# A change to a kernel

A Trainium2 kernel in raw Bass. Each change is traced through the code before it is run; then its result is given, and at the end why.

## The inputs

From the reference program:

~~~python
kernel_name = 'mk_hybrid_d2_jaxref_r8_23c462'
~~~

The reference program's inputs, by name, type and shape:

~~~text
L0_attn_a_x: float32 [8, 512, 128]
L0_attn_a_Wq: float32 [128, 64]
L0_attn_a_Wk: float32 [128, 64]
L0_attn_a_Wv: float32 [128, 128]
L0_attn_a_Wgk1: float32 [128, 16]
L0_attn_a_Wgk2: float32 [16, 64]
L0_attn_a_bgk2: float32 [64]
L0_attn_a_Wg: float32 [128, 128]
L0_attn_a_gnw: float32 [8]
L0_attn_a_Wo: float32 [128, 128]
L0_attn_b_q_w: float32 [128, 128]
L0_attn_b_q_b: float32 [128]
L0_attn_b_k_w: float32 [128, 128]
L0_attn_b_k_b: float32 [128]
L0_attn_b_v_w: float32 [128, 128]
L0_attn_b_v_b: float32 [128]
L0_attn_b_out_w: float32 [128, 128]
L0_attn_b_out_b: float32 [128]
L0_attn_b_proj: float32 [32, 8]
L0_attn_b_gamma: float32 [128]
L0_attn_b_beta: float32 [128]
L0_ffn_W1: float32 [512, 128]
L0_ffn_W2: float32 [128, 512]
L0_ffn_ln_g: float32 [128]
L0_ffn_ln_b: float32 [128]
L0_ffn_router_W: float32 [64, 128]
L0_ffn_router_b: float32 [64]
L0_ffn_raw_U: float32 [64, 128]
L0_ffn_raw_V: float32 [64, 128]
L0_ffn_gamma: float32 [1, 1, 128]
L1_attn_a_Wq: float32 [256, 128]
L1_attn_a_Wk: float32 [256, 128]
L1_attn_a_Wv: float32 [1024, 128]
L1_attn_a_Wo: float32 [128, 1024]
L1_attn_b_norm_w: float32 [128]
L1_attn_b_in_proj_w: float32 [772, 128]
L1_attn_b_conv_w: float32 [512, 4]
L1_attn_b_conv_b: float32 [512]
L1_attn_b_dt_bias: float32 [4]
L1_attn_b_A_log: float32 [4]
L1_attn_b_D: float32 [4]
L1_attn_b_gnorm_w: float32 [256]
L1_attn_b_out_proj_w: float32 [128, 256]
L1_ffn_wq: float32 [128, 128]
L1_ffn_wk: float32 [128, 128]
L1_ffn_wv: float32 [128, 128]
L1_ffn_wo: float32 [128, 128]
L1_ffn_w_router: float32 [128, 8]
L1_ffn_wg: float32 [8, 128, 384]
L1_ffn_wu: float32 [8, 128, 384]
L1_ffn_wd: float32 [8, 384, 128]
L1_ffn_g1: float32 [128]
L1_ffn_g2: float32 [128]
~~~

## The kernel

This version passes the check below. Parts that the changes do not touch are left out, as marked.

~~~python
from contextlib import ExitStack
import concourse.bass as bass
from concourse import mybir
import numpy as np
F32 = mybir.dt.float32
BF16 = mybir.dt.bfloat16
ALU = mybir.AluOpType
ACT = mybir.ActivationFunctionType
AX = mybir.AxisListType.X
P = 128
SEQS, SEQ_LEN, DIM = 8, 512, 128
TILES = SEQ_LEN // P
HEADS = 16
STAGES = "gla ffn favor ffn taylor moe ssd moe"
class Steps:
    def __init__(self, eng, sem, s, per):
        self.eng, self.sem, self.s, self.per, self.n = eng, sem, s, per, 0
    def __call__(self, ins):
        ins.then_inc(self.sem, 1)
        self.n += 1
        self.eng.wait_ge(self.sem, self.s * self.per + self.n)
    def end(self):
        assert self.n == self.per, (self.n, self.per)
# ... lines 24 to 27 left out
def parameter_blocks(i):
# ... lines 29 to 63 left out
    for n in "qk":
        weight, bias = b.pop(f"favor_{n}_w").reshape(P, 2, 1, 64), f(f"L0_attn_b_{n}_b").reshape(2, 1, 64)
# ... lines 66 to 119 left out
def placed(blocks):
    at, out, groups = 0, {}, {}
    for group, starts in GROUPS.items():
        first = at
# ... lines 124 to 131 left out
def carry_wait(nc, spare):
    return nc.vector.tensor_copy(spare[:, 0:1], spare[:, 1:2])
# ... lines 134 to 138 left out
class Norm:
    def __init__(self, nc, ctx, k, name, eps, rms=False):
        sb = lambda n, shape: ctx.enter_context(nc.sbuf_tensor(f"{name}_{n}", shape, F32))
        sem = lambda n: k.semaphore(ctx, f"{name}_{n}")
# ... lines 143 to 145 left out
        self.dve_step, self.act_step = sem("dve_step"), sem("act_step")
# ... lines 147 to 149 left out
        self.step = Steps(dve, self.dve_step, s, per)
# ... lines 151 to 169 left out
        nc, step = self.nc, self.step
# ... lines 171 to 183 left out
        last = nc.tensor.transpose(bank[:, t * P:(t + 1) * P], r, ident)
    return last
class InputNorm:
    def __init__(self, nc, ctx, k, name, eps, second_eps=None, source=None, rms=False):
        sb = lambda n, shape: ctx.enter_context(nc.sbuf_tensor(f"{name}_{n}", shape, F32))
        sem = lambda n: k.semaphore(ctx, f"{name}_{n}")
# ... lines 190 to 204 left out
        step, ready = self.step, phase * len(self.eps)
# ... lines 206 to 246 left out
def gla_stage(nc, k, n_stage):
    with ExitStack() as ctx:
        sb = lambda name, shape: ctx.enter_context(nc.sbuf_tensor("gla_" + name, shape, F32))
        sem = lambda name: k.semaphore(ctx, "gla_" + name)
# ... lines 251 to 259 left out
        dve_step, act_step, gate_step, out_taken = (sem(n) for n in ("dve_step", "act_step", "gate_step", "out_taken"))
# ... lines 261 to 267 left out
        po, pg, pm, py = p_tile[0]
        pxT, pz = p_tile[1][0:2]
        w = k.w
        with nc.Block() as block:
            @block.vector
            def _(dve):
# ... lines 274 to 279 left out
                def sequence(s, more):
                    step = Steps(dve, dve_step, s, 2)
                    xs = k.x[:, bass.ds(s * TILES, TILES), :]
# ... lines 283 to 332 left out
                def sequence(s, more):
                    step = Steps(act, act_step, s, 2)
                    for t in range(TILES):
                        act.wait_ge(kvq_done, s * TILES + t + 1)
                        if t >= 2:
                            act.wait_ge(kv_ready, s * TILES + t - 1)
                        nc.scalar.copy(val[:, t % 2, :], p_tile[t % 2][1][:, :]).then_inc(val_ready, 1)
                    act.wait_ge(o_done, s + 1)
                    nc.scalar.activation(osq[:, :], po[:, :], ACT.Square).then_inc(osq_ready, 1)
                    if more:
                        turn_rows(s + 1)
                    act.wait_ge(ms_done, s + 1)
                    step(nc.scalar.activation(olog[:, :], pm[:, :], ACT.Ln, bias=k.const(1e-5)))
                    nc.scalar.activation(orstd[:, :], olog[:, :], ACT.Exp, scale=-0.5).then_inc(orstd_ready, 1)
                    if more:
                        low_rank(s + 1)
                    act.wait_ge(g_done, s + 1)
                    step(nc.scalar.activation(gsil[:, :], pg[:, :], ACT.Silu))
                    nc.scalar.copy(gsil[:, :], gsil[:, :]).then_inc(gsil_ready, 1)
                    if more:
                        decays(s + 1)
                    step.end()
# ... lines 355 to 411 left out
def ffn_stage(nc, k, n_stage):
    NB = 64
    LOG1P = log1p_series()
    with ExitStack() as ctx:
        sb = lambda name, shape: ctx.enter_context(nc.sbuf_tensor(f"ffn{n_stage}_{name}", shape, F32))
        sem = lambda name: k.semaphore(ctx, f"ffn{n_stage}_{name}")
# ... lines 418 to 425 left out
        total, total_tanh, factor = sb("total", [P, TILES]), sb("total_tanh", [P, TILES]), sb("factor", [P, TILES])
        hz, hzT = sb("hz", [P, TILES, P]), sb("hzT", [NB, 512])
        hidden = sb("hidden", [P, 4, 512])
        chain_step, dve_step, act_step, out_taken = (sem(n) for n in ("chain_step", "dve_step", "act_step", "out_taken"))
        norms_ready, inv_guess, unit_ready = sem("norms_ready"), sem("inv_guess"), sem("unit_ready")
        xinT_done, xinT_ready, ynT_done, yT_ready = (sem(n) for n in ("xinT_done", "xinT_ready", "ynT_done", "yT_ready"))
        logits_done, logits_ready, u_ready, total_ready, tanh_ready, latent_done = (
            sem(n) for n in ("logits_done", "logits_ready", "u_ready", "total_ready", "tanh_ready", "latent_done"))
        hz_ready, hzT_done, hzT_ready, hidden_done, hidden_ready, out_done = (
            sem(n) for n in ("hz_ready", "hzT_done", "hzT_ready", "hidden_done", "hidden_ready", "out_done"))
        pxT, pyT, pr, pz, ph0, ph1, plat, py = k.banks
        latent = plat[:, 0:TILES * NB].rearrange("p (t n) -> p t n", n=NB)
        router_out = pr[:, 0:TILES * NB].rearrange("p (t n) -> p t n", n=NB)
        with nc.Block() as block:
            @block.vector
            def _(dve):
# ... lines 442 to 477 left out
                def sequence(s, more):
                    step = Steps(dve, dve_step, s, 5)
                    if more:
                        normalise(s + 1)
                    dve.wait_ge(total_ready, s + 1)
                    step(nc.vector.tensor_scalar(factor[:, :], total[:, :], 1e-6, None, ALU.add))
                    step(nc.vector.reciprocal(factor[:, :], factor[:, :]))
                    dve.wait_ge(tanh_ready, s + 1)
                    step(nc.vector.tensor_tensor(factor[:, :], factor[:, :], total_tanh[:, :], ALU.mult))
                    step(nc.vector.tensor_tensor(rest[:, :, :], rest[:, :, :], factor[:, :].unsqueeze(2).broadcast_to([P, TILES, NB]), ALU.mult))
                    dve.wait_ge(latent_done, s + 1)
                    nc.vector.tensor_tensor(hz[:, :, 0:NB], latent, rest[:, :, :], ALU.mult).then_inc(hz_ready, 1)
                    if more:
                        route(s + 1)
                    dve.wait_ge(out_done, s + 1)
                    xs = k.x[:, bass.ds(s * TILES, TILES), :]
                    step(nc.vector.tensor_tensor(xs, xs, py[:, :].rearrange("p (t d) -> p t d", d=P), ALU.add))
                    carry_wait(nc, k.spare).then_inc(out_taken, 1)
                    step.end()
# ... lines 497 to 499 left out
                carry_wait(nc, k.spare).then_inc(out_taken, 1)
# ... lines 501 to 504 left out
            def _(act):
# ... lines 506 to 515 left out
                def turn_rows(s):
                    act.wait_ge(ynT_done, s + 1)
                    nc.scalar.activation(yT[:, :], pyT[:, :], ACT.Identity, scale=w("ffn_ln_g"), bias=w("ffn_ln_b")).then_inc(yT_ready, 1)
# ... lines 519 to 530 left out
                def sequence(s, more):
                    act.wait_ge(total_ready, s + 1)
                    nc.scalar.activation(total_tanh[:, :], total[:, :], ACT.Tanh).then_inc(tanh_ready, 1)
                    if more:
                        turn_rows(s + 1)
                    act.wait_ge(hzT_done, s + 1)
                    nc.scalar.activation(hzT[:, :], pz[0:NB, :], ACT.Identity, scale=unit_scale[:, :]).then_inc(hzT_ready, 1)
                    if more:
                        exp_and_gelu(s + 1)
# ... lines 540 to 546 left out
            def _(pe):
# ... lines 548 to 568 left out
                def sequence(s, more):
                    if more:
                        route(s + 1)
                    pe.wait_ge(hz_ready, s + 1)
                    transpose_tiles(nc, pe, pz, lambda t: hz[:, t, :], w("ident")).then_inc(hzT_done, 1)
                    if more:
                        latents(s + 1)
                    pe.wait_ge(hidden_ready, s * 4 + 4)
                    pe.wait_ge(hzT_ready, s + 1)
                    pe.wait_ge(out_taken, s + 1)
                    for t in range(TILES):
                        c = slice(t * P, (t + 1) * P)
                        for m in range(4):
                            mm(py[:, c], hidden[:, m, c], w("ffn_w2")[:, m * P:(m + 1) * P], start=(m == 0), stop=False)
                        last = mm(py[:, c], hzT[:, c], v_gamma[:, :], start=False, stop=True)
                    last.then_inc(out_done, 1)
                    if more:
                        hidden_layer(s + 1)
# ... lines 587 to 592 left out
def favor_stage(nc, k, n_stage):
    M, D, VW = 32, 8, 16
    GROUP = 4
    ROWS = (0, 2, 1, 3)
    UNITS = 3 * TILES
    SCALE = D ** -0.5
    with ExitStack() as ctx:
        sb = lambda name, shape: ctx.enter_context(nc.sbuf_tensor("favor_" + name, shape, F32))
        sem = lambda name: k.semaphore(ctx, "favor_" + name)
# ... lines 602 to 610 left out
        weights = sb("weights", [P, 2, TILES, 512])
# ... lines 612 to 614 left out
        dve_step, set_up, pool_set_up, xin_ready = sem("dve_step"), sem("set_up"), sem("pool_set_up"), sem("xin_ready")
        xnT_done, xnT_ready, qk_done, v_done, v_ready, qk_ready = (
            sem(n) for n in ("xnT_done", "xnT_ready", "qk_done", "v_done", "v_ready", "qk_ready"))
        feat_done, feat_ready, score_done, weight_ready, added_done, state_ready, sum_done, sum_ready = (
            sem(n) for n in ("feat_done", "feat_ready", "score_done", "weight_ready", "added_done", "state_ready", "sum_done", "sum_ready"))
        den_done, attn_ready, out_done, out_read, res_ready = (
            sem(n) for n in ("den_done", "attn_ready", "out_done", "out_read", "res_ready"))
# ... lines 622 to 624 left out
        p_den, p_out = p_sum, p_sum[0]
        with nc.Block() as block:
            @block.gpsimd
            def _(pool):
                nc.gpsimd.memset(vals[:, :, :], 0.0).then_inc(pool_set_up, 1)
                pool.wait_ge(pool_set_up, 1)
                nc.gpsimd.memset(vals[:, :, VW + D:VW + D + 1], 1.0).then_inc(set_up, 1)
            @block.vector
            def _(dve):
# ... lines 634 to 638 left out
                def values(s):
                    dve.wait_ge(v_done, s + 1)
                    nc.vector.tensor_tensor(vals[:, :, VW:VW + D].rearrange("p (t h) d -> p t h d", h=HEADS),
                                            p_v[:, :].rearrange("p (t h d) -> p t h d", h=HEADS, d=D),
                                            w("favor_v_b").rearrange("p (h d) -> p h d", d=D).unsqueeze(1).broadcast_to([P, TILES, HEADS, D]),
                                            ALU.add).then_inc(v_ready, 1)
                def sequence(s, more):
                    step = Steps(dve, dve_step, s, 7)
                    for c in range(TILES):
                        if c >= 2:
                            dve.wait_ge(sum_done, s * TILES + c - 1)
                        for n, r in enumerate(ROWS):
                            dve.wait_ge(score_done, (s * TILES + c) * GROUP + r + 1)
                            nc.vector.tensor_tensor(weights[:, c % 2, r, :].rearrange("p (g i) -> p g i", i=P),
                                                    p_feat[r][:, :].rearrange("p (g i) -> p g i", i=P),
                                                    w("causal").unsqueeze(1).broadcast_to([P, TILES, P]), ALU.mult).then_inc(weight_ready, 1)
                        if c < TILES - 1:
                            dve.wait_ge(added_done, s * (TILES - 1) + c + 1)
                            own = w("favor_own").unsqueeze(1).broadcast_to([P, TILES, GROUP * VW])
                            add = p_add[:, 0:TILES * GROUP * VW].rearrange("p (g v) -> p g v", v=GROUP * VW)
                            if c == 0:
                                nc.vector.tensor_tensor(state[:, 1, :, :], add, own, ALU.mult).then_inc(state_ready, 1)
                            else:
                                step(nc.vector.tensor_tensor(added[:, :, :], add, own, ALU.mult))
                                dve.wait_ge(state_ready, s * (TILES - 1) + c)
                                nc.vector.tensor_tensor(state[:, (c + 1) % 2, :, :], state[:, c % 2, :, :], added[:, :, :], ALU.add).then_inc(state_ready, 1)
                        if c == 1 and more:
                            outer.scale(s + 1, lambda t: xn[:, t, :])
                    for n in range(2):
                        dve.wait_ge(den_done, s * 2 + n + 1)
# ... lines 669 to 674 left out
                    dve.wait_ge(out_done, s + 1)
                    step(nc.vector.tensor_tensor(res[:, :, :], p_out[:, :].rearrange("p (t d) -> p t d", d=P), xin[:, :, :], ALU.add))
                    nc.vector.tensor_tensor(res[:, :, :], res[:, :, :], w("favor_out_b").unsqueeze(1).broadcast_to([P, TILES, P]),
                                            ALU.add).then_inc(res_ready, 1)
                    carry_wait(nc, k.spare).then_inc(out_read, 1)
# ... lines 680 to 685 left out
                    xs = k.x[:, bass.ds(s * TILES, TILES), :]
# ... lines 687 to 691 left out
                carry_wait(nc, k.spare).then_inc(out_read, 1)
# ... lines 693 to 696 left out
            def _(act):
# ... lines 698 to 704 left out
                def queries_and_keys(s):
                    for n in range(4):
                        out, bank = (q, kk)[n // 2], p_qk[n % 2]
                        act.wait_ge(qk_done, s * 4 + n + 1)
                        for rows, func in ((slice(0, 64), ACT.Identity), (slice(64, P), ACT.Square)):
                            nc.scalar.activation(out[rows, n % 2, :], bank[rows, :], func, scale=SCALE,
                                                 bias=biases[rows, n // 2, n % 2:n % 2 + 1]).then_inc(qk_ready, 1)
                def features(s):
                    for n in range(UNITS):
# ... lines 714 to 719 left out
                        elif n % 2 == 1:
# ... lines 721 to 728 left out
                def sequence(s, more):
                    if more:
                        turn_rows(s + 1)
                    for n in range(2):
                        act.wait_ge(sum_done, (s + 1) * TILES)
                        nc.scalar.copy(attn[:, n, :], p_sum[n][:, :]).then_inc(sum_ready, 1)
                    if more:
                        queries_and_keys(s + 1)
                        features(s + 1)
                    post.first_guess(act, s)
                with act.Fori(0, SEQS - 1) as s:
# ... lines 740 to 742 left out
            def _(pe):
# ... lines 744 to 761 left out
                def features(s, first, last):
                    for n in range(first, last):
# ... lines 764 to 775 left out
                def sequence(s, more):
                    def scores(c):
# ... lines 778 to 780 left out
                        else:
                            pe.wait_ge(weight_ready, (s * TILES + c) * GROUP)
                        for g in range(TILES):
                            for r in range(GROUP):
# ... lines 785 to 788 left out
                    def add_chunk(c):
# ... lines 790 to 793 left out
                        for g in range(TILES):
                            n = c * HEADS + g * GROUP
                            last = mm(p_add[:, g * GROUP * VW:(g + 1) * GROUP * VW], kf_tok[:, c, g * P:(g + 1) * P],
                                      vals[:, n:n + GROUP, VW:2 * VW], start=True, stop=True)
                        last.then_inc(added_done, 1)
                    def sums(c):
# ... lines 800 to 809 left out
                        for e in range(2):
                            pe.wait_ge(weight_ready, (s * TILES + c) * GROUP + 2 * e + 2)
                            for n in range(2):
                                for quarter in range(4):
                                    g, r = 2 * n + quarter // 2, quarter % 2 * 2 + e
                                    first = c == 0 and e == 0
                                    last = mm(p_sum[n][quarter * M:(quarter + 1) * M, tokens],
                                              vals[:, c * HEADS + g * GROUP + r, (1 - e) * VW:(3 - e) * VW],
                                              weights[:, c % 2, r, g * P:(g + 1) * P],
                                              start=first, stop=first, skip_group_check=not first)
                        last.then_inc(sum_done, 1)
                    scores(0)
                    for c in range(TILES):
# ... lines 823 to 825 left out
                        elif more:
                            turn_rows(s + 1)
                        sums(c)
                    if more:
                        project_qk(s + 1)
                    for n in range(2):
                        pe.wait_ge(sum_ready, s * 2 + n + 1)
                        mm(p_den[n][:, :], w("favor_den"), attn[:, n, :], start=True, stop=True).then_inc(den_done, 1)
# ... lines 834 to 837 left out
                    for t in range(TILES):
                        for n in range(2):
                            last = mm(p_out[:, t * P:(t + 1) * P], attn[:, n, t * P:(t + 1) * P], w("favor_out_rows")[:, n * P:(n + 1) * P],
                                      start=(n == 0), stop=(n == 1))
                    last.then_inc(out_done, 1)
# ... lines 843 to 848 left out
                with pe.Fori(0, SEQS - 1) as s:
                    sequence(s, True)
                sequence(SEQS - 1, False)
def taylor_stage(nc, k, n_stage):
    D, HALF = 64, 32
    C = 32.0 ** -0.5
    QUADS, GROUP = HEADS // 4, 4
    SQUARES, UNITS = 6, 2
    STEPS = (((0, 0),), ((1, 0), (3, 384)), ((2, 0),))
    USED, FLAT = (512, 512, 256), (0, 512, 1024)
    with ExitStack() as ctx:
        sb = lambda name, shape: ctx.enter_context(nc.sbuf_tensor("taylor_" + name, shape, F32))
        sem = lambda name: k.semaphore(ctx, "taylor_" + name)
        w = k.w
        outer = InputNorm(nc, ctx, k, "taylor_outer", 1e-5)
        xin, xinT = sb("xin", [P, TILES, P]), sb("xinT", [P, 512])
# ... lines 865 to 872 stand in the diff
        den_done, den_ready, sum_done, y_ready = sem("den_done"), sem("den_ready"), sem("sum_done"), sem("y_ready")
        out_done, out_taken = sem("out_done"), sem("out_taken")
        p_score, p_den, p_sum, p_out = k.banks[0:4], k.banks[4], k.banks[5:7], k.banks[7]
        def causal(b):
            return w("taylor_causal")[:, FLAT[b]:FLAT[b] + USED[b]].unsqueeze(1).broadcast_to([P, 2, USED[b]])
# ... lines 878 to 883 stand in the diff
                outer.statistics(dve, 0)
                def weigh(s, n, b):
                    for side in range(2):
# ... lines 887 to 924 stand in the diff
                nc.scalar.preload_act_table_set("natural_log_exp_and_others")
                outer.first_guesses(act, 0)
                def take_rows(s):
                    act.wait_ge(rows_turned, s + 1)
                    nc.scalar.copy(xinT[:, :].rearrange("p (t d) -> p t d", d=P), k.psum[:, 0:4, 256:384]).then_inc(rows_taken, 1)
                def take(at, outs):
# ... lines 931 to 935 left out
                def take_values(at, half):
                    take(at, [vals[:, 2 * side:2 * side + 2, half * 512:(half + 1) * 512] for side in range(2)])
                def square(s, n, b):
                    for side in range(2):
                        act.wait_ge(score_done[side], ((s * QUADS + n) * 3 + b + 1) * 2)
                        nc.scalar.activation(part(n, side, b), k.psum[:, 2 * side:2 * side + 2, 0:USED[b]], ACT.Square,
# ... lines 942 to 952 stand in the diff
                        elif more and n == 3:
                            take_values(at, 0)
                        elif more:
                            if n == 1:
                                take_rows(s + 1)
                            take_qk(at, n - 1)
# ... lines 959 to 965 left out
                with act.Fori(0, SEQS - 1) as s:
# ... lines 967 to 969 left out
            def _(pe):
# ... lines 971 to 977 left out
                def project_qk(half):
                    for n in range(4):
                        of, quad = n // 2, 2 * half + n % 2
                        weight = w(("taylor_wq", "taylor_wk")[of])[:, quad * P:(quad + 1) * P]
                        ins = mm(p_score[n][:, :], weight, xinT[:, :], start=True, stop=True)
                        if n % 2 == 1:
                            ins.then_inc(unit_done[of], 1)
# ... lines 985 to 989 left out
                def scores(n, b):
                    for j, c in STEPS[b]:
                        for g in range(GROUP):
                            rows = slice(32 * g, 32 * g + 32)
                            ins = mm(p_score[g][:, c:c + 512 - j * P], ks[rows, n % QUADS, j * P:(j + 1) * P],
                                     qs[rows, n % QUADS, j * P:512], start=True, stop=True)
                            if j == STEPS[b][-1][0]:
                                ins.then_inc(score_done[g // 2], 1)
                def sums(n, b, bank, stationary):
                    for j, c in STEPS[b]:
                        for g in range(GROUP):
                            last = mm(bank[32 * g:32 * g + 32, j * P:512], stationary(j, n * GROUP + g),
# ... lines 1002 to 1012 stand in the diff
                    last.then_inc(sum_done, 1)
                def output(n, first, last):
                    for i in range(first, last):
                        half, t = i // TILES, i % TILES
                        opens = n == 0 and half == 0 and t == 0
# ... lines 1018 to 1056 stand in the diff
                                pe.wait_ge(rows_taken, s + 2)
                            if n == 0:
                                project_values(1)
                            elif n == 3:
# ... lines 1061 to 1068 stand in the diff
                pe.wait_ge(unit_taken, 1 * UNITS)
                project_qk(1)
                pe.wait_ge(unit_taken, 2 * UNITS)
                project_values(0)
                pe.wait_ge(unit_taken, 3 * UNITS)
                for b in range(3):
# ... lines 1075 to 1083 stand in the diff
    PAIRS, QUADS, UNITS, SLOTS = HEADS // 2, HEADS // 4, 3, 4
    SCALE = D ** -0.5
    ROWS = 6 * D
    BY_QUERIES = ((3, 0),), ((2, 0), (0, 384)), ((1, 0),)
    BY_KEYS = ((0, 0),), ((1, 0), (3, 384)), ((2, 0),)
    USED = (512, 512, 256)
    FLAT = (0, 512, 1024)
# ... lines 1091 to 1094 left out
    with ExitStack() as ctx:
        sb = lambda name, shape, dt=F32: ctx.enter_context(nc.sbuf_tensor(f"attn{n_stage}_{name}", shape, dt))
        sem = lambda name: k.semaphore(ctx, f"attn{n_stage}_{name}")
# ... lines 1098 to 1104 left out
        biggest, big_parts = sb("biggest", [P, TILES, HEADS]), sb("big_parts", [P, TILES, QUADS, 2, 2, 2], BF16)
        max_rows = sb("max_rows", [8, 2, 512], BF16)
        weights = sb("weights", [P, SLOTS, 2, 1280])
# ... lines 1108 to 1110 left out
        set_up, pool_set_up, dve_step, rec_step = sem("set_up"), sem("pool_set_up"), sem("dve_step"), sem("rec_step")
        pool_step = [sem(f"pool_step{n}") for n in range(2)]
# ... lines 1113 to 1118 left out
        score_done, weight_ready, masked, sum_done, sum_ready = (
            sem(n) for n in ("score_done", "weight_ready", "masked", "sum_done", "sum_ready"))
# ... lines 1121 to 1125 left out
        quad = lambda s, m: s * QUADS + m + 1
        sent = lambda s, m: (2 * s + m // 2 + 1) * 64
        front = lambda s: s < SEQS
        with nc.Block() as block:
            @block.vector
            def _(dve):
# ... lines 1132 to 1134 left out
                def turn_products(s, n, first, last):
                    for r in range(first, last):
# ... lines 1137 to 1141 left out
                def row_max(s, p, u):
                    dve.wait_ge(row_done, unit(s, p, u))
                    rows = p_rows[unit(s, p, u) % 2]
                    for i, c in BY_QUERIES[u]:
                        n = (i + 1) * P
                        for e in range(2):
                            last = nc.vector.tensor_tensor_reduce(rows[:, e, c:c + n], rows[:, e, c:c + n], w("attn_future")[:, 512 - n:512], -1.0, 3e38,
                                                                  ALU.add, ALU.min, biggest[:, i, 2 * p + e:2 * p + e + 1])
                    last.then_inc(row_read, 1)
                def split_max(s, m):
                    dve.wait_ge(row_read, unit(s, 2 * m + 1, UNITS - 1))
                    if quad(s, m) > QUADS:
                        dve.wait_ge(max_done, quad(s, m) - QUADS)
                    heads = biggest[:, :, 4 * m:4 * m + 4].rearrange("p t (r e) -> p t r e", e=2)
                    high, low = (big_parts[:, :, m, :, n, :] for n in range(2))
                    step = Steps(dve, dve_step, s * QUADS + m, 1)
                    step(nc.vector.tensor_copy(high, heads))
                    nc.vector.tensor_tensor(low, heads, high, ALU.subtract).then_inc(split_ready, 1)
                    step.end()
                def normalize(s, n):
                    dve.wait_ge(turned_done, 2 * s + n + 1)
                    sums = p_m[:, :].rearrange("p (t h v) -> p t h v", h=PER, v=VW)
                    own = normed[:, :, n * PER * D:(n + 1) * PER * D].rearrange("p t (h d) -> p t h d", d=D)
                    step = Steps(dve, rec_step, 2 * s + n, 1)
                    step(nc.vector.reciprocal(inv_den[:, :, :], sums[:, :, :, D]))
                    nc.vector.tensor_tensor(own, sums[:, :, :, 0:D], inv_den[:, :, :].unsqueeze(3).broadcast_to([P, TILES, PER, D]), ALU.mult).then_inc(norm_ready, 1)
                    step.end()
                def add_input(s):
# ... lines 1170 to 1172 left out
                    nc.vector.tensor_tensor(h, h, p_m[:, :], ALU.add).then_inc(h_ready, 1)
# ... lines 1174 to 1183 left out
                for s in range(SEQS):
                    for t in range(PAIRS):
                        ahead = (s, t + 4) if t < 4 else (s + 1, t - 4)
                        for u in range(UNITS):
                            if ahead[0] < SEQS:
                                row_max(*ahead, u)
# ... lines 1190 to 1202 left out
                        if t % 2 and ahead[0] < SEQS:
                            split_max(ahead[0], ahead[1] // 2)
# ... lines 1205 to 1208 left out
            def _(pool):
# ... lines 1210 to 1225 left out
                def split(s, n, first, last):
# ... lines 1227 to 1244 left out
                def mask(s, p, u):
                    pool.wait_ge(weight_ready, unit(s, p, u))
# ... lines 1247 to 1296 left out
            def _(act):
# ... lines 1298 to 1300 left out
                def take_turned(s):
                    act.wait_ge(xrT_done, s + 1)
                    nc.scalar.activation(xrT[:, s % 2, :], p_m[:, :], ACT.Identity, scale=w("attn_g1"), bias=k.const(0.0)).then_inc(xrT_ready, 1)
# ... lines 1304 to 1312 left out
                def take_max(s, m):
                    act.wait_ge(max_done, quad(s, m))
# ... lines 1315 to 1317 left out
                def weigh(s, p, u):
                    if u == 0 and unit(s, p, u) > SLOTS * UNITS:
                        act.wait_ge(sum_done, s * QUADS + p // 2 - 1)
                    act.wait_ge(score_done, unit(s, p, u))
                    nc.scalar.activation(weights[:, p % SLOTS, :, FLAT[u]:FLAT[u] + USED[u]], p_score[:, :, 0:USED[u]],
                                         ACT.Exp, scale=SCALE).then_inc(weight_ready, 1)
                def take_sums(s, n):
                    act.wait_ge(sum_done, quad(s, 2 * n + 1))
# ... lines 1326 to 1367 left out
            def _(sp):
# ... lines 1369 to 1380 left out
                def send_max(s, m):
                    sp.wait_ge(max_copied, quad(s, m))
# ... lines 1383 to 1400 left out
            def _(pe):
# ... lines 1402 to 1404 left out
                def turn_rows(s):
                    pe.wait_ge(xr_ready, (s + 1) * TILES)
                    if s == 1:
                        pe.wait_ge(max_copied, quad(0, 0))
                    if s > 1:
                        pe.wait_ge(max_copied, quad(s - 2, 3))
# ... lines 1411 to 1425 left out
                def project_values(s):
                    pe.wait_ge(max_copied, quad(s, 1))
# ... lines 1428 to 1443 left out
                def turn_max(s, m):
                    pe.wait_ge(split_ready, quad(s, m))
                    if m == 0:
# ... lines 1447 to 1450 left out
                        else:
                            pe.wait_ge(max_copied, quad(s - 1, 3))
# ... lines 1453 to 1462 left out
                    if m == 3:
                        if s == 0:
                            pe.wait_ge(max_copied, quad(0, 2))
# ... lines 1466 to 1482 left out
                def sums(s, m, tiles):
                    n, e_of_rows = m // 2, m % 2
                    for j in tiles:
# ... lines 1486 to 1499 left out
                        first = e_of_rows == 0 and j == 0
# ... lines 1501 to 1525 left out
                def output(s):
                    pe.wait_ge(back_ready, s + 1)
                    for t in range(TILES):
                        last = mm(p_m[:, t * P:(t + 1) * P], normedT[:, t * P:(t + 1) * P], w("attn_wo"), start=True, stop=True)
                    last.then_inc(o_done, 1)
# ... lines 1531 to 1539 left out
                for s in range(SEQS):
                    for t in range(PAIRS):
                        ahead = (s, t + 4) if t < 4 else (s + 1, t - 4)
# ... lines 1543 to 1586 left out
def expert_stage(nc, k, n_stage):
# ... lines 1588 to 1590 left out
    with ExitStack() as ctx:
        sb = lambda name, shape, dt=F32: ctx.enter_context(nc.sbuf_tensor(f"moe{n_stage}_{name}", shape, dt))
        sem = lambda name: k.semaphore(ctx, f"moe{n_stage}_{name}")
# ... lines 1594 to 1602 left out
        dve_step = sem("dve_step")
# ... lines 1604 to 1676 left out
            def _(pool):
                for s in range(SEQS):
                    if s < 2:
                        pool.wait_ge(norm.vector_step, norm.steps_after[s])
                    if s >= 2:
                        pool.wait_ge(hrT_done, s - 1)
                    for t in range(TILES):
                        row = s * TILES + t
                        last = nc.gpsimd.tensor_scalar(hr[:, s % 2, t, :], k.h[:, row, :], norm.rstd[0][:, row:row + 1], None, ALU.mult)
                    last.then_inc(hr_ready, 1)
                for s in range(SEQS):
                    pool.wait_ge(down_free, (s + 1) * EXPERTS + 2)
                    rows = slice(s * TILES, (s + 1) * TILES)
                    nc.gpsimd.tensor_tensor(k.x[:, rows, :], k.x[:, rows, :], k.h[:, rows, :], ALU.add).then_inc(acc_ready, 1)
                pool.wait_ge(acc_ready, SEQS)
            @block.scalar
            def _(act):
                k.await_parameters(act, "moe")
                nc.scalar.preload_act_table_set("natural_log_exp_and_others")
                norm.first_guesses(act, 0)
                norm.first_guesses(act, 1)
                for s in range(SEQS):
                    act.wait_ge(hrT_done, s + 1)
                    if s >= 2:
                        act.wait_ge(logits_done, s - 1)
                        act.wait_ge(low_ready, s - 1)
                    nc.scalar.activation(hrT[:, s % 2, :], p_t[:, :], ACT.Identity, scale=w("attn_g2"), bias=k.const(0.0)).then_inc(hrT_ready, 1)
                    nc.scalar.activation(hrT_parts[:, 0, s * 512:(s + 1) * 512], p_t[:, :], ACT.Identity, scale=w("attn_g2"), bias=k.const(0.0)).then_inc(high_ready, 1)
                act.wait_ge(top_ready, 1)
                nc.scalar.activation(e_top[:, :, :], e_top[:, :, :], ACT.Exp).then_inc(e_ready, 1)
                def sequence(s):
                    for n in range(EXPERTS * HT):
                        act.wait_ge(gate_done, s * EXPERTS * HT + n + 1)
                        if n >= 2:
                            act.wait_ge(prod_ready, s * EXPERTS * HT + n - 1)
                        nc.scalar.activation(gate[:, n % 2, :], p_gate[n % 2][:, :], ACT.Silu).then_inc(gate_ready, 1)
                with act.Fori(0, SEQS) as s:
                    sequence(s)
# ... lines 1715 to 1761 left out
def ssd_stage(nc, k, n_stage):
    H, HD, INNER = 4, 64, 256
    LOG1P = log1p_series()
    with ExitStack() as ctx:
        sb = lambda name, shape: ctx.enter_context(nc.sbuf_tensor("ssd_" + name, shape, F32))
        sem = lambda name: k.semaphore(ctx, "ssd_" + name)
# ... lines 1768 to 1782 left out
        dve_step, conv_step, dt_step, act_step, set_up = (sem(n) for n in ("dve_step", "conv_step", "dt_step", "act_step", "set_up"))
# ... lines 1784 to 1789 left out
        off_done, add_done, diag_done, state_ready, y_ready, ynT_done, ynT_ready, out_done, out_taken, xin_ready = (
# ... lines 1791 to 1793 left out
        p_yn, p_out = (p_t, p_seg), p_diag
        with nc.Block() as block:
            @block.vector
            def _(dve):
# ... lines 1798 to 1824 left out
                def sequence(s, more):
# ... lines 1826 to 1835 left out
                            last = nc.vector.tensor_scalar(after_da[:, b, h, :], w("after"), da[:, c, h:h + 1], None, ALU.mult)
# ... lines 1837 to 1848 left out
                    def back(c):
                        b = c % 2
                        add = p_add[:, 0:INNER].rearrange("p (h d) -> p h d", d=HD)
# ... lines 1852 to 1883 left out
                    xs = k.x[:, bass.ds(s * TILES, TILES), :]
# ... lines 1885 to 1900 left out
            def _(act):
# ... lines 1902 to 1910 left out
                def channels(s, m):
                    act.wait_ge(chan_done, s * 4 + m + 1)
                    nc.scalar.copy(padded[:, m, 3:515], p_chan[:, :])
                    nc.scalar.activation(conv[:, m, :], p_chan[:, :], ACT.Identity, scale=w("ssd_conv_w")[:, 4 * m + 3:4 * m + 4],
                                         bias=w("ssd_conv_b")[:, m:m + 1]).then_inc(padded_ready, 1)
# ... lines 1916 to 2078 left out
        k.spare = ctx.enter_context(nc.sbuf_tensor("spare", [P, 2], F32))
# ... lines 2080 to 2092 left out
        def w(name):
            at, rows, cols = places[name]
            group = next(g for g, (a, z) in groups.items() if a <= at < z)
            at -= groups[group][0]
            return held[group][0:rows, at:at + cols]
# ... lines 2098 to 2106 left out
        k.const = lambda v: consts[:, CONSTS.index(v):CONSTS.index(v) + 1]
# ... lines 2108 to 2117 left out
            def _(sp):
                sp.dma_start(k.x[:, :, :], x_tiles).then_inc(x_loaded, 16)
                for g in groups:
                    if g not in LATE + (SPLIT,):
                        load(sp, g)
                sp.wait_ge(x_loaded, 16)
            @block.vector
            def _(dve):
                for n, v in enumerate(CONSTS):
                    nc.vector.memset(consts[:, n:n + 1], v).then_inc(consts_set, 1)
                nc.vector.memset(k.spare[:, :], 0.0).then_inc(consts_set, 1)
                dve.wait_ge(consts_set, len(CONSTS) + 1)
# ... lines 2130 to 2134 left out
            def _(sp):
                for g in EARLY:
                    sp.wait_ge(loaded[g], 16)
# ... lines 2138 to 2148 left out
                def _(sp):
                    a, z = groups[SPLIT]
                    for n, c in enumerate(chunks):
                        sp.dma_start(whole[:, c].rearrange("p (r c) -> p r c", c=RUN),
                                     w_dram[:, a:z][:, c].rearrange("p (r c) -> p r c", c=RUN)).then_inc(chunk_loaded[n], 16)
                    for g in LATE:
                        load(sp, g)
                @block.scalar
                def _(act):
                    for n, c in enumerate(chunks):
                        act.wait_ge(chunk_loaded[n], 16)
                        nc.scalar.copy(k.expert_parts[:, 0, c], whole[:, c]).then_inc(high_ready, 1)
                @block.vector
                def _(dve):
                    for n, c in enumerate(chunks):
                        dve.wait_ge(chunk_loaded[n], 16)
                        dve.wait_ge(high_ready, n + 1)
                        nc.vector.tensor_tensor(k.expert_parts[:, 1, c], whole[:, c], k.expert_parts[:, 0, c], ALU.subtract).then_inc(low_ready, 1)
                    dve.wait_ge(low_ready, 4)
# ... lines 2168 to 2180 left out
            def _(sp):
                for g in groups:
                    if g != SPLIT:
                        sp.wait_ge(loaded[g], 16)
                sp.dma_start(out_tiles, k.x[:, :, :]).then_inc(stored, 16)
                sp.wait_ge(stored, 16)
# ... lines 2187 to 2202 left out
~~~

## The check

Each version is built for the chip and then run in the instruction-level simulator with its race detector on. The run must end, and the outputs must be finite and agree with the reference within bounds. A version can fail by a data race, a semaphore race, a deadlock, NaN or inf, wrong values, a read of memory that it has not written, or a refusal by the build. The simulator fills memory that was never written with NaN and refuses most reads of bytes that still belong to an earlier tile. The race detector takes semaphore waits and drains, with what follows from them, as order. Queue order serves between TensorE's matmuls and transposes, except in the row-tile case below; on another engine it does not order a compute instruction's write after an earlier compute instruction's read, whatever the distance. It also counts as data races, when nothing orders them, two engines on one PSUM bank and 32-partition quadrant, reads included; two matmuls from different row tiles of one tiling mode into one bank and quadrant; and two Pool instructions in which different Q7 cores both read or both write the same 16 partitions, the cores being counted from each operand's start partition. A wait on an engine's compute instruction covers its earlier compute instructions. Most reads of SBUF or PSUM bytes last written under another tensor's name are refused, padding included.

## Change 1, to the kernel above

~~~diff
--- before.py
+++ after.py
@@ -865,8 +865,9 @@
         qs, ks = sb("q", [P, QUADS, 512]), sb("k", [P, QUADS, 512])
         vals = sb("vals", [P, TILES, HEADS * D])
         weights = sb("weights", [P, 2, GROUP, 1280])
+        total = sb("total", [P, 2, GROUP, 384])
         den, y = sb("den", [P, 512]), sb("y", [P, 2, 2, 512])
-        dve_step = sem("dve_step")
+        dve_step, total_ready = sem("dve_step"), sem("total_ready")
         rows_turned, rows_taken = sem("rows_turned"), sem("rows_taken")
         unit_done, unit_taken = (sem("unit_done0"), sem("unit_done1")), sem("unit_taken")
         score_done, square_ready, weight_ready = (sem("score_done0"), sem("score_done1")), sem("square_ready"), sem("weight_ready")
@@ -878,6 +879,20 @@
         def part(n, side, b):
             return weights[:, n % 2, 2 * side:2 * side + 2, FLAT[b]:FLAT[b] + USED[b]]
         with nc.Block() as block:
+            @block.gpsimd
+            def _(pool):
+                def quad(quads, n):
+                    of = lambda first, size: weights[:, n % 2, :, first:first + size]
+                    step = Steps(pool, total_ready, quads, 3)
+                    pool.wait_ge(weight_ready, quads * SQUARES + 4)
+                    step(nc.gpsimd.tensor_tensor(total[:, n % 2, :, :], of(128, 384), of(512, 384), ALU.add))
+                    step(nc.gpsimd.tensor_tensor(total[:, n % 2, :, 256:384], total[:, n % 2, :, 256:384], of(896, 128), ALU.add))
+                    pool.wait_ge(weight_ready, quads * SQUARES + 6)
+                    step(nc.gpsimd.tensor_tensor(total[:, n % 2, :, 128:384], total[:, n % 2, :, 128:384], of(1024, 256), ALU.add))
+                    step.end()
+                with pool.Fori(0, SEQS) as s:
+                    for n in range(QUADS):
+                        quad(s * QUADS + n, n)
             @block.vector
             def _(dve):
                 k.await_parameters(dve, "taylor")
@@ -887,38 +902,38 @@
                         dve.wait_ge(square_ready, (s * QUADS + n) * SQUARES + 2 * b + side + 1)
                         nc.vector.scalar_tensor_tensor(part(n, side, b), part(n, side, b), 0.5, causal(b), ALU.add,
                                                        ALU.mult).then_inc(weight_ready, 1)
-                def sequence(s, more):
-                    step = Steps(dve, dve_step, s, QUADS + 1)
+                def add_output(s):
+                    dve.wait_ge(out_done, s + 1)
+                    xs = k.x[:, bass.ds(s * TILES, TILES), :]
+                    nc.vector.tensor_tensor(xs, xs, p_out[:, :].rearrange("p (t d) -> p t d", d=P), ALU.add).then_inc(out_taken, 1)
+                def sequence(s, first, more):
+                    step = Steps(dve, dve_step, s, QUADS)
                     def normalise(n, half):
                         dve.wait_ge(sum_done, (s * QUADS + n) * 2 + half + 1)
                         nc.vector.tensor_tensor(y[:, n % 2, half, :], p_sum[half][:, :], den[:, :], ALU.mult).then_inc(y_ready, 1)
                     for n in range(QUADS):
-                        ahead = more or n + 1 < QUADS
+                        if more or n + 1 < QUADS:
+                            for b in range(3):
+                                weigh(s, n + 1, b)
+                        if n == 0 and not first:
+                            add_output(s - 1)
                         dve.wait_ge(den_ready, s * QUADS + n + 1)
                         step(nc.vector.reciprocal(den[:, :], den[:, :]))
-                        if ahead:
-                            weigh(s, n + 1, 0)
                         normalise(n, 0)
-                        if ahead:
-                            weigh(s, n + 1, 1)
                         normalise(n, 1)
-                        if ahead:
-                            weigh(s, n + 1, 2)
                         if n == 0 and more:
                             outer.scale(s + 1, lambda t: xin[:, t, :])
-                    dve.wait_ge(out_done, s + 1)
-                    xs = k.x[:, bass.ds(s * TILES, TILES), :]
-                    step(nc.vector.tensor_tensor(xs, xs, p_out[:, :].rearrange("p (t d) -> p t d", d=P), ALU.add))
-                    carry_wait(nc, k.spare).then_inc(out_taken, 1)
                     step.end()
                 outer.scale(0, lambda t: xin[:, t, :])
                 outer.statistics(dve, 1)
-                carry_wait(nc, k.spare).then_inc(out_taken, 1)
                 for b in range(3):
                     weigh(0, 0, b)
-                with dve.Fori(0, SEQS - 1) as s:
-                    sequence(s, True)
-                sequence(SEQS - 1, False)
+                sequence(0, True, True)
+                with dve.Fori(1, SEQS - 1) as s:
+                    sequence(s, False, True)
+                sequence(SEQS - 1, False, False)
+                add_output(SEQS - 1)
+                dve.wait_ge(out_taken, SEQS)
             @block.scalar
             def _(act):
                 k.await_parameters(act, "taylor")
@@ -942,11 +957,11 @@
                                              bias=k.const(4.0 / 32.0 ** 0.5), scale=C).then_inc(square_ready, 1)
                 def sequence(s, more):
                     for n in range(QUADS):
-                        act.wait_ge(den_done, s * QUADS + n + 1)
-                        nc.scalar.activation(den[:, :], p_den[:, :], ACT.Identity, bias=k.const(1e-12)).then_inc(den_ready, 1)
                         if more or n + 1 < QUADS:
                             for b in range(3):
                                 square(s, n + 1, b)
+                        act.wait_ge(den_done, s * QUADS + n + 1)
+                        nc.scalar.activation(den[:, :], p_den[:, :], ACT.Identity, bias=k.const(1e-12)).then_inc(den_ready, 1)
                         at = 3 + s * QUADS + n
                         if n == 0:
                             take_values(at, 1)
@@ -1002,11 +1017,13 @@
                                       weights[:, n % 2, g, FLAT[b] + c:FLAT[b] + c + 512 - j * P],
                                       start=(j == 0), stop=(j == 0), skip_group_check=(j > 0))
                     return last
-                def denominators(s, n, b):
-                    pe.wait_ge(weight_ready, (s * QUADS + n) * SQUARES + 2 * b + 2)
-                    last = sums(n, b, p_den, lambda j, h: w("ones")[:, 0:32])
-                    if b == 2:
-                        last.then_inc(den_done, 1)
+                def denominators(s, n):
+                    pe.wait_ge(total_ready, (s * QUADS + n + 1) * 3)
+                    for g in range(GROUP):
+                        mm(p_den[32 * g:32 * g + 32, 0:128], w("ones")[:, 0:32], weights[:, n % 2, g, 0:128], start=True, stop=True)
+                    for g in range(GROUP):
+                        last = mm(p_den[32 * g:32 * g + 32, 128:512], w("ones")[:, 0:32], total[:, n % 2, g, :], start=True, stop=True)
+                    last.then_inc(den_done, 1)
                 def values(n, half):
                     for b in range(3):
                         last = sums(n, b, p_sum[half], lambda j, h: vals[:, j, h * D + half * HALF:h * D + (half + 1) * HALF])
@@ -1018,39 +1035,28 @@
                         ins = mm(p_out[:, t * P:(t + 1) * P], y[:, n % 2, half, t * P:(t + 1) * P], w("taylor_wo")[:, (2 * n + half) * P:(2 * n + half + 1) * P],
                                  start=opens, stop=opens, skip_group_check=not opens)
                     return ins
-                def sequence(s, more):
+                def sequence(s, first, more):
                     for n in range(QUADS):
                         ahead = more or n + 1 < QUADS
                         quads = s * QUADS + n
-                        if n != 1:
-                            denominators(s, n, 0)
-                        denominators(s, n, 1)
-                        denominators(s, n, 2)
                         pe.wait_ge(unit_taken, (s * QUADS + (n if more else min(n, 1)) + 3) * UNITS)
                         if ahead:
                             pe.wait_ge(square_ready, (quads + 1) * SQUARES)
                             scores(n + 1, 0)
+                        pe.wait_ge(weight_ready, (quads + 1) * SQUARES)
+                        if not (first and n == 0):
+                            pe.wait_ge(y_ready, quads * 2)
                         values(n, 0)
-                        if n > 0:
-                            if n == 1:
-                                pe.wait_ge(out_taken, s + 1)
-                            pe.wait_ge(y_ready, quads * 2)
-                            output(n - 1, 0, 2)
                         if ahead:
                             pe.wait_ge(square_ready, (quads + 1) * SQUARES + 2)
                             scores(n + 1, 1)
                         values(n, 1)
-                        if n > 0:
-                            output(n - 1, 2, 4)
                         if ahead:
                             pe.wait_ge(square_ready, (quads + 1) * SQUARES + 4)
                             if more and n == 1:
                                 turn_rows(s + 1)
                             scores(n + 1, 2)
-                        if n > 0:
-                            output(n - 1, 4, 8)
-                        else:
-                            denominators(s, 1, 0)
+                        denominators(s, n)
                         if n == 0 or more:
                             pe.wait_ge(square_ready, (quads + 2) * SQUARES)
                             if n == 1:
@@ -1061,8 +1067,12 @@
                                 project_values(0)
                             else:
                                 project_qk(n - 1)
-                    pe.wait_ge(y_ready, (s + 1) * QUADS * 2)
-                    output(3, 0, 8).then_inc(out_done, 1)
+                        if n == 1 and not first:
+                            pe.wait_ge(out_taken, s)
+                        if n > 0:
+                            output(n - 1, 0, 8)
+                        elif not first:
+                            output(3, 0, 8).then_inc(out_done, 1)
                 turn_rows(0)
                 pe.wait_ge(rows_taken, 1)
                 project_qk(0)
@@ -1075,9 +1085,12 @@
                     if b > 0:
                         pe.wait_ge(square_ready, 2 * b)
                     scores(0, b)
-                with pe.Fori(0, SEQS - 1) as s:
-                    sequence(s, True)
-                sequence(SEQS - 1, False)
+                sequence(0, True, True)
+                with pe.Fori(1, SEQS - 1) as s:
+                    sequence(s, False, True)
+                sequence(SEQS - 1, False, False)
+                pe.wait_ge(y_ready, SEQS * QUADS * 2)
+                output(3, 0, 8).then_inc(out_done, 1)
 def attention_stage(nc, k, n_stage):
     D, VW = 8, 16
     PER = P // VW
~~~

### Trace

1. Hunks in order.
- Taylor allocations: new SBUF `total` [P,2,4,384], new semaphore `total_ready`.
- New Pool block: three adds per quad from `weights` into `total`.
- Vector: all three `weigh(s, n+1, b)` move ahead of the reciprocal; the output add becomes `add_output`, run one sequence late; both `carry_wait`s go; `out_taken` loses its initial increment; `dve_step` goes from 5 to 4 per sequence; first sequence peeled.
- Scalar: squares of n+1 precede the `den` copy of n.
- PE: `denominators` becomes eight matmuls into `p_den` (bank 4); `values` waits on `weight_ready` and `y_ready`; `output(n-1)` moves to the iteration's end; `output(3)` goes to the next sequence's n=0, with a final one after the loop.

2. Is the pre-summed denominator the same sum? `STEPS` and `FLAT` put j=0 at 0:512 (queries 0:512), j=1 at 512:896 (128:512), j=3 at 896:1024 (384:512), j=2 at 1024:1280 (256:512). `total` spans queries 128:512. `of(128, 384)` + `of(512, 384)` is j0+j1; `256:384` gains j3 (queries 384:512); `128:384` gains j2 (queries 256:512). Queries 0:128 come from `weights[..., 0:128]`. Shapes are [128,4,384], [128,4,128], [128,4,256] on both sides. The sum is complete.

3. Are the Pool's reads ready? `weigh` increments twice per b, so `quads * SQUARES + 4` means b0 and b1 are weighed, covering columns 128:1024; `+ 6` covers 1024:1280. While Pool reads b0 and b1, Vector may be writing b2 of that slot, which is different bytes. All operands are SBUF and start at partition 0, so each Q7 core keeps its own partitions. `Steps` waits after each add: values 3q+1, 3q+2, 3q+3, which orders the in-place adds; only Pool increments `total_ready`.

4. Slot reuse in `weights` and `total`. `square(n+1)` overwrites the slot of n-1. It waits on `score_done` of `scores(n+1, ·)`, issued in PE iteration n, after `denominators(n-1)` and both `values(n-1)`. The Trainium skill (TensorE) says matmuls complete in program order, so the PE reads are over; `denominators(n-1)` waited for `total_ready`, so Pool's reads are over too. For `total`, Pool's quad n+2 follows `weight_ready` of n+2, hence square(n+2), hence scores(n+2,0), hence denominators(n). Every byte PE reads in `total` was written by Pool's first add.

5. `p_den` in bank 4. Each quadrant gets two closed `start=True` matmuls on 0:128 and 128:512. The second clears bits but not data, by the skill's PSUM page, and nothing accumulates, so Scalar reads both parts. The four g outputs are column tiles with full-height K in different quadrants, so no row tile conflict. Can denominators(n+1) overwrite before Scalar has read n? PE iteration n+1 waits `y_ready` ≥ (quads+1)*2 in terms of n before `values`, which needs normalise(n), which waits `den_ready` of n. That wait also protects SBUF `den`: Scalar rewrites it only after `den_done`, after both normalises of n. The first trip has no predecessor, and `not (first and n == 0)` skips only that one.

6. `p_sum` and `y`. values(n,0) and values(n,1) write banks 5 and 6 after both normalises of n-1. During normalise(n,0) on bank 5 PE writes bank 6 only. `y[n % 2]` is rewritten by normalise(n) after `sum_done` of values(n); output(n-2) ended in PE iteration n-1. Across sequences: normalise(1) of s rewrites slot 1 after values(1), which follows output(3) of s-1 at the end of iteration 0. The reads of `output` need y of n-1, covered by the `y_ready` wait in the same iteration.

7. `out_done`, `out_taken`, `p_out`. s=0: n=0 emits no output, n=1..3 emit output(0..2). s=1, n=0 emits output(3) with out_done=1. Vector at s=1, n=0 waits `out_done` ≥ 1, adds, out_taken=1; PE at n=1 waits `out_taken` ≥ 1 before the opening output(0). Middle s=4: out_done 4, out_taken 4. s=7: both 7; then the tail waits `y_ready` ≥ 64, raises out_done to 8, and Vector ends on out_taken 8. Counts agree, and bank 7 is never touched by both at once.

8. Does a removed `carry_wait` leave a write of `k.x` unordered? The initial one stood after `outer.statistics(dve, 1)`, whose reads precede `add_output(0)`. Its role is now taken by `weigh(0, 0, b)`: those come after statistics, PE waits on their `weight_ready` before values, and out_done follows. A wait on an engine's compute instruction covers its earlier compute instructions, so the order holds. Reads by `outer.scale(s)` are likewise behind PE's turned rows and later out_done. The sequence's own one carried a completed add; the add now increments `out_taken` itself.

9. Deadlock trial, middle s, n=0. PE: scores(1,0); values need y of the former n=3, done by Vector in its previous sequence; scores(1,1), values, scores(1,2). Scalar squares each in turn, Vector weighs them, then waits `out_done`. PE denominators(0) needs Pool, whose inputs were weighed one iteration earlier. PE waits squares of quad 1, projects, emits output(3), and Vector goes on. Scalar's den follows its squares, and `den_done` comes without needing the takes. n=1: rows are turned, scores(2,2), denominators, then `rows_taken`; Scalar reaches take_rows after den, while PE has written only bank 4. n=3: scores go to quad 0 of s+1. Last sequence, n=3: no scores, `unit_taken` ≥ 64 with 3+28+1 takes of 2. No cycle appears.

10. Score banks 0-3. Each `scores(n+1, b)` still waits the previous squares; projections wait all squares of n+1; the next scores wait `unit_taken`. Moving squares before den shifts none of these waits.

11. Vector steps: one reciprocal per n, four per sequence, matching `QUADS`; the loop from 1 continues at 4s+1. Reciprocal(n) overwriting den after normalise(n-1)'s reads is ordered through y_ready, PE, den_done and den_ready.

12. Space: `total` adds 12 KiB per partition; the whole sum cannot be formed, since `held` and other parts are left out. Bare `s` in `pe.wait_ge(out_taken, s)` and `s - 1` are expressions of the kind the code already gives to waits and slices; their handling is not shown.

13. Weighing up: no fault was found. The riskiest new access is Pool's read of `weights` against Scalar's later overwrite, closed by `pe.wait_ge(total_ready, (s * QUADS + n + 1) * 3)` before the next scores. What remains is the unseen space total. The forecast is that the version passes.

Verdict before the run: it passes the check (chance of passing: 86 in 100).

### Result

The version passed the check. It also gave the right result on a Trainium2 chip.

## Why change 1 passed

A near version failed with a data race:

~~~text
RaceCondition: Single-core race (core 0)
WRITE(taylor_total) without proper synchronization with prior op READ(taylor_total) which is PE instruction #2661, but this WRITE is only synchronized with PE instructions through #2636.
Prior Instruction I-4211 :  PE Matmult out=[dt.float32@bank_set+2176:[[4096, 32], [1, 384]]] in=[dt.float32@taylor_total_set:[[1536, 128], [1, 384]], dt.float32@resident_set+384:[[512, 128], [1, 32]]] start_tensor_calc=True stop_tensor_calc=True tile_size=(128, 32) tile_position=(0, 0) 
[cut]
~~~

From that version to this one:

~~~diff
--- before.py
+++ after.py
@@ -866,7 +866,7 @@
         vals = sb("vals", [P, TILES, HEADS * D])
         weights = sb("weights", [P, 2, GROUP, 1280])
-        total = sb("total", [P, GROUP, 384])
+        total = sb("total", [P, 2, GROUP, 384])
         den, y = sb("den", [P, 512]), sb("y", [P, 2, 2, 512])
-        dve_step, pool_step, total_ready = sem("dve_step"), sem("pool_step"), sem("total_ready")
+        dve_step, total_ready = sem("dve_step"), sem("total_ready")
         rows_turned, rows_taken = sem("rows_turned"), sem("rows_taken")
         unit_done, unit_taken = (sem("unit_done0"), sem("unit_done1")), sem("unit_taken")
@@ -884,10 +884,10 @@
                 def quad(quads, n):
                     of = lambda first, size: weights[:, n % 2, :, first:first + size]
-                    step = Steps(pool, pool_step, quads, 2)
+                    step = Steps(pool, total_ready, quads, 3)
                     pool.wait_ge(weight_ready, quads * SQUARES + 4)
-                    step(nc.gpsimd.tensor_tensor(total[:, :, :], of(128, 384), of(512, 384), ALU.add))
-                    step(nc.gpsimd.tensor_tensor(total[:, :, 256:384], total[:, :, 256:384], of(896, 128), ALU.add))
+                    step(nc.gpsimd.tensor_tensor(total[:, n % 2, :, :], of(128, 384), of(512, 384), ALU.add))
+                    step(nc.gpsimd.tensor_tensor(total[:, n % 2, :, 256:384], total[:, n % 2, :, 256:384], of(896, 128), ALU.add))
                     pool.wait_ge(weight_ready, quads * SQUARES + 6)
-                    nc.gpsimd.tensor_tensor(total[:, :, 128:384], total[:, :, 128:384], of(1024, 256), ALU.add).then_inc(total_ready, 1)
+                    step(nc.gpsimd.tensor_tensor(total[:, n % 2, :, 128:384], total[:, n % 2, :, 128:384], of(1024, 256), ALU.add))
                     step.end()
                 with pool.Fori(0, SEQS) as s:
@@ -1019,9 +1019,9 @@
                     return last
                 def denominators(s, n):
-                    pe.wait_ge(total_ready, s * QUADS + n + 1)
+                    pe.wait_ge(total_ready, (s * QUADS + n + 1) * 3)
                     for g in range(GROUP):
                         mm(p_den[32 * g:32 * g + 32, 0:128], w("ones")[:, 0:32], weights[:, n % 2, g, 0:128], start=True, stop=True)
                     for g in range(GROUP):
-                        last = mm(p_den[32 * g:32 * g + 32, 128:512], w("ones")[:, 0:32], total[:, g, :], start=True, stop=True)
+                        last = mm(p_den[32 * g:32 * g + 32, 128:512], w("ones")[:, 0:32], total[:, n % 2, g, :], start=True, stop=True)
                     last.then_inc(den_done, 1)
                 def values(n, half):
~~~

The easiest place to break is reuse of `total`. Pool's first add for quad n+1 waits only `weight_ready` at `quads * SQUARES + 4`. Behind that wait stand the squares of b0 and b1, hence `scores(n + 1, 0)` and `scores(n + 1, 1)`. PE issues both before `denominators(s, n)` in the same iteration, so the wait says nothing about PE's reads of `total` for quad n.

The near version had one slot, `total[:, :, :]`. Its message names a `taylor_total` write against PE Matmult #2661, known complete only through #2636. The 384-column read with `tile_position=(0, 0)` fits the g=0 matmul of `denominators`; the writer is cut, likely the next quad's first add.

Here `total[:, n % 2, :, :]` moves the next write to quad n+2. Its wait stands behind `scores(n + 2, 0)` and `scores(n + 2, 1)`, issued in PE iteration n+1, after `denominators(s, n)`. QUADS is 4, so the alternation holds across sequences. The skill's TensorE page says matmuls complete in program order. The rule comes from the check and the message: a write needs waits or drains, with what follows from them, that cover another engine's earlier read of the same bytes. `total_ready` now counts three per quad, matched by `* 3`.

The trace in hindsight. The forecast was right. Step 4 decided it: its chain from quad n+2 through `scores(n+2,0)` to `denominators(n)` is the cover that the near version's next write of `total`, at quad n+1, lacks. Step 6 is false in "PE writes bank 6 only": `normalise` follows `den_ready`, hence `denominators(n)`, which PE issues after both `values(n, ...)`; banks 5 and 6 are then finished until `y_ready`, and PE can be writing banks 0-3 or 7. Its conclusion stands. Step 13 ranks Pool's read of `weights` as riskiest, while the near failure was on `total`, already closed in step 4. Step 8 rests partly on left-out reads of `k.x` in `InputNorm`. Step 12 could not form the space sum; the result settles that doubt and the bare `s` expressions.

To carry over. When a producer engine refills a buffer for the next unit, check whether its wait descends from something issued after the consumer's last read; if it descends from work issued earlier in the consumer's iteration, one slot races and two slots may close it.
